# A change to a kernel

A Trainium2 kernel in raw Bass. Each change is traced through the code before it is run; then its result is given, and at the end why.

## The inputs

From the reference program:

~~~python
kernel_name = 'mk_gnn_preln_d2_gnn_r8_14eea4'
~~~

The reference program's inputs, by name, type and shape:

~~~text
x: float32 [12500, 32]
src: int32 [400000]
dst: int32 [400000]
edge_attr_32: float32 [400000, 32]
edge_attr_4: float32 [400000, 4]
edge_weight: float32 [400000]
L1_gnn_W1: float32 [32, 64]
L1_gnn_b1: float32 [64]
L1_gnn_W2: float32 [64, 256]
L1_gnn_b2: float32 [256]
L1_gnn_si_w0: float32 [8, 8]
L1_gnn_si_w1: float32 [8, 8]
~~~

## The kernel

This version passes the check below. Parts that the changes do not touch are left out, as marked.

~~~python
from contextlib import ExitStack
import concourse.bass as bass
from concourse import mybir
P = 128
G = 5
SUP = G * P
HALF = SUP // 2
WIN = 64
RING = 4
MUL = 8
D = 4 * MUL
HID = 64
BLK = MUL * MUL
WN = 4 * BLK
HV = (MUL // 2) * 3 * MUL
PEG = 3
GB = 8
JG = 4
EPS = 1e-5
F32 = mybir.dt.float32
BF16 = mybir.dt.bfloat16
I32 = mybir.dt.int32
ALU = mybir.AluOpType
ACT = mybir.ActivationFunctionType
AX = mybir.AxisListType.X
def largest_divisor(n, most):
    return max(k for k in range(1, most + 1) if n % k == 0)
def gnn_two_layers(nc, x, src_t, src_flat, dst_flat, dst_t, ew_t, sh_t, ft, w1_2, b1_2, w2_aug, si_mat, iota,
                   lane, blocks, ident, sel, out):
    N = x.shape[0]
    S = src_t.shape[0]
    T = S * G
    NP = largest_divisor(N, 125)
    J = N // NP
    GR = J // JG
    GU = largest_divisor(GR, 5)
    CH = GR // GU
    SPP = largest_divisor(S, 125)
    SK = S // SPP
    FULL = S // RING
    NWIN = -(-N // WIN)
    AW = NWIN * WIN + WIN
    NC = -(-N // (GB * P))
    KD = NC * GB * D
    assert NC * D <= 512
    assert J % JG == 0 and FULL >= 2 and GU >= 2
    def uses(r):
        return FULL + (1 if r < S % RING else 0)
    def pool_tiles(r):
        return G - 1 if r < PEG else G
    def before(b, r, k):
        return b + (r - k) // RING, (r - k) % RING
    with ExitStack() as ctx:
        def sb(name, shape, dt=F32):
            return ctx.enter_context(nc.sbuf_tensor(name, shape, dt))
        def psum(name, shape):
            return ctx.enter_context(nc.psum_tensor(name, shape, F32))
        def sem(name):
            return ctx.enter_context(nc.semaphore(name))
        def sems(name):
            return [sem(f"{name}{r}") for r in range(RING)]
        h0_dram = nc.dram_tensor("h0_table", [N, D], F32).ap()
        h1_dram = nc.dram_tensor("h1_table", [N, D], F32).ap()
        base_dram = nc.dram_tensor("base_table", [S], I32).ap()
        span_dram = nc.dram_tensor("span_table", [S], I32).ap()
        w_ps = psum("w_ps", [P, 2, 3, 512])
        hp_ps = psum("hp_ps", [P, 512])
        sc_ps = psum("sc_ps", [P, 512])
        wts_ps = [w_ps[:, q].rearrange("p k n -> p (k n)")[:, 0:G * WN].rearrange("p (g n) -> p g n", g=G)
                  for q in range(2)]
        sums_ps = sc_ps[:, 0:2 * WIN].rearrange("p (k n) -> p k n", k=2)
        total0_ps = sc_ps[0:D, 2 * WIN:3 * WIN]
        total1_ps = [w_ps[0:D, q, 2, 256:256 + WIN] for q in range(2)]
        fold_ps = w_ps[:].rearrange("p q k n -> p (q k) n")
        acc = sb("acc", [D, AW])
        x_sb = sb("x_sb", [NP, J * D])
# ... lines 77 to 85 left out
        base_row, span_row = sb("base_row", [1, S], I32), sb("span_row", [1, S], I32)
# ... lines 87 to 92 left out
        wide_dst, wide_near = sb("wide_dst", [P, G]), sb("wide_near", [P, G])
        id_sb = sb("id_sb", [P, P])
        sel_sb = sb("sel_sb", [P, 2, D])
        sums_sb = sb("sums_sb", [P, 2, WIN])
        w1_sb = sb("w1_sb", [P, P])
        b1_sb = sb("b1_sb", [P, 1])
        w2_sb = sb("w2_sb", [P, WN])
        si_raw, si_sb = sb("si_raw", [JG * D, JG * D]), sb("si_sb", [JG * D, JG * D])
        idx = sb("idx", [P, RING, G], I32)
        ew_sb = sb("ew_sb", [P, RING, G])
        z = sb("z", [P, RING, G, D])
        onehot = sb("onehot", [P, RING, G, WIN])
        ft_sb = sb("ft_sb", [P, RING, HALF])
        sh_sb = sb("sh_sb", [P, RING, G, 4])
        hid = sb("hid", [P, 2, SUP])
        coef = sb("coef", [P, G, MUL + D])
        vsh = sb("vsh", [P, G, MUL, 3])
        p011 = sb("p011", [P, G, MUL, MUL])
        t011 = sb("t011", [P, G, MUL])
        p101 = sb("p101", [P, G, MUL, 3 * MUL])
        prod1 = sb("prod1", [P, 2, G, 2 * MUL, MUL])
        prod2 = sb("prod2", [P, 2, G, P])
        parts = stage_flat[:, 0:3 * KD // 2].bitcast(BF16).rearrange("p (t c b d) -> p t c b d", t=3, c=NC, b=GB)
        flat_parts = parts.rearrange("p t c b d -> p t (c b d)")
        table = big[:, 0:KD]
# ... lines 118 to 128 left out
        cleared, ones_set, pads_set = sem("cleared"), sem("ones_set"), sem("pads_set")
# ... lines 130 to 133 left out
        res_out = sem("res_out")
        si_scaled, feat_staged, turned, turned_copied, si_done, si_added = (
            sem(n) for n in ("si_scaled", "feat_staged", "turned", "turned_copied", "si_done", "si_added"))
        idx0_in, z0_in, ew_in = sems("idx0_in"), sems("z0_in"), sems("ew_in")
        msg0_ready, sum0_ready, acc0_done = sem("msg0_ready"), sem("sum0_ready"), sem("acc0_done")
        keys_in = [sem(f"keys_in{r}") for r in range(PEG)]
        table_padded, table_in, split_act, split_dve = (
            sem(n) for n in ("table_padded", "table_in", "split_act", "split_dve"))
        key_step, pick_ready, picked, group_step = (
            sem(n) for n in ("key_step", "pick_ready", "picked", "group_step"))
        idx1_in, z1_in, sh_in, ft_in = sems("idx1_in"), sems("z1_in"), sems("sh_in"), sems("ft_in")
        hidpre_ready, hid_ready, wts_ready, wts_used = (
            sem(n) for n in ("hidpre_ready", "hid_ready", "wts_ready", "wts_used"))
        prod_step, msg1_ready, sum1_ready, sum1_copied, total1_ready, acc1_done = (
            sem(n) for n in ("prod_step", "msg1_ready", "sum1_ready", "sum1_copied", "total1_ready", "acc1_done"))
        def supertiles(eng, body, lag=0):
            for s in range(RING):
                body(0, s, s)
            with eng.Fori(1, FULL) as b:
                for r in range(RING):
                    body(b, r, None)
            for s in range(FULL * RING, S + lag):
                body(s // RING, s % RING, s)
        def groups(eng, body):
            for k in range(GU):
                body(k, k, True, 0)
            if GR > GU:
                with eng.Fori(1, GR // GU) as g:
                    for k in range(GU):
                        body(g * GU + k, k, False, g)
# ... lines 164 to 173 left out
        wide_partial, wide_copied = sem("wide_partial"), sem("wide_copied")
        def if_wide(eng):
            eng.wait_ge(span_ready, 1)
            return eng.If(eng.value_load(span_max[0:1, 0:1], min_val=0, max_val=N - 1) >= WIN)
        block = ctx.enter_context(nc.Block())
        @block.sync
        def _(sp):
# ... lines 181 to 187 left out
            def store_features(turn, dram):
                for c in range(CH):
                    sp.wait_ge(h_ready, turn * CH + c + 1)
                    cols = slice(c * J // CH * D, (c + 1) * J // CH * D)
                    sp.dma_start(dram.rearrange("(p j) d -> p (j d)", p=NP)[:, cols], big[0:NP, cols]).then_inc(h_out, 16)
# ... lines 193 to 196 left out
                def load_piece(q):
                    sp.dma_start(table[:, cuts[q] * D:cuts[q + 1] * D].rearrange("a (k d) -> a k d", d=D),
                                 h0_dram[cuts[q] * P:cuts[q + 1] * P].rearrange("(k a) d -> a k d", a=P)
                                 ).then_inc(table_in, 16)
# ... lines 201 to 215 left out
                             ).then_inc(tab_in, 16)
                load_piece(3)
            def load0(b, r, s):
                n = b * RING + r
                if s is None or s >= RING:
                    sp.wait_ge(z0_in[r], b * 16 * pool_tiles(r))
                    sp.nop(nofuse=True)
                    sp.wait_ge(msg0_ready, n - RING + 1)
                    sp.nop(nofuse=True)
                sp.dma_start(idx[:, r, :], src_t[n]).then_inc(idx0_in[r], 16)
                sp.dma_start(ew_sb[:, r, :], ew_t[n]).then_inc(ew_in[r], 16)
                if r < PEG:
                    sp.dma_start(key_in[:, r, :], src_flat[n, :, (G - 1) * P:G * P].to_broadcast([P, P])
                                 ).then_inc(keys_in[r], 16)
                if s == RING - 1:
                    load_tables()
            supertiles(sp, load0)
            def wide_loads(layer, loads):
                with if_wide(sp):
                    with sp.Fori(0, S) as n:
                        sp.wait_ge(wide_free[layer], n + 1)
                        for to, of in loads:
                            sp.dma_start(to, of[n]).then_inc(wide_in[layer], 16)
                    sp.wait_ge(wide_free[layer], S + 1)
            wide_loads(0, [(idx[:, 0, :], src_t), (ew_sb[:, 0, :], ew_t)])
            store_features(1, h1_dram)
            def load1(b, r, s):
                n = b * RING + r
                if s is not None and s < RING:
                    sp.wait_ge(z0_in[r], uses(r) * 16 * pool_tiles(r))
                else:
                    sp.wait_ge(z1_in[r], b * 16 * G)
                sp.dma_start(idx[:, r, :], src_t[n]).then_inc(idx1_in[r], 16)
                if s is None or s >= RING:
                    sp.wait_ge(hidpre_ready, n - RING + 1)
                sp.dma_start(ft_sb[0:2 * D, r, :], ft[n]).then_inc(ft_in[r], 16)
                if s is None or s >= RING:
                    sp.wait_ge(msg1_ready, n - RING + 1)
                sp.dma_start(sh_sb[:, r].rearrange("p g c -> p (g c)"), sh_t[n]).then_inc(sh_in[r], 16)
            supertiles(sp, load1)
            wide_loads(1, [(idx[:, 0, :], src_t), (ft_sb[0:2 * D, 0, :], ft), (sh_sb[:, 0].rearrange("p g c -> p (g c)"), sh_t)])
            sp.wait_ge(added[1], GR)
            sp.dma_start(out.rearrange("(p j) d -> p (j d)", p=NP), x_sb[:]).then_inc(res_out, 16)
            sp.wait_ge(res_out, 16)
        @block.gpsimd
        def _(pool):
# ... lines 262 to 265 left out
            pool.memset(hid[HID:], 0.0).then_inc(cleared, 1)
            pool.wait_ge(cleared, 3)
            pool.memset(hid[HID:HID + 1], 1.0).then_inc(ones_set, 1)
            def gathers(rows, idx_in, z_in, used, tiles):
                def gather(b, r, s):
                    n = b * RING + r
                    pool.wait_ge(idx_in[r], (b + 1) * 16)
                    if s is None or s >= RING:
                        pool.nop(nofuse=True)
                        pool.wait_ge(used, n - RING + 1)
                    pool.nop(nofuse=True)
                    for u in range(tiles(r)):
                        pool.indirect_dma_start(
                            z[:, r, u, :], None, rows,
                            bass.IndirectOffsetOnAxis(ap=idx[:, r, u:u + 1], axis=0)).then_inc(z_in[r], 16)
                return gather
            pool.wait_ge(ones_set, 1)
            pool.nop(nofuse=True)
            pool.wait_ge(h_out, 16 * CH)
            pool.memset(table[:, N // P * D:KD], 0.0).then_inc(table_padded, 1)
            supertiles(pool, gathers(h0_dram, idx0_in, z0_in, sum0_ready, pool_tiles))
            def wide_gathers(layer, rows, loads):
                with if_wide(pool):
                    with pool.Fori(0, S) as n:
                        pool.wait_ge(wide_in[layer], (n + 1) * 16 * loads)
                        pool.nop(nofuse=True)
                        for u in range(G):
                            pool.indirect_dma_start(
                                z[:, 0, u, :], None, rows,
                                bass.IndirectOffsetOnAxis(ap=idx[:, 0, u:u + 1], axis=0)).then_inc(wide_z[layer], 16)
# ... lines 296 to 310 left out
            pool.memset(acc[:], 0.0).then_inc(cleared, 1)
            pool.wait_ge(h_out, 32 * CH)
            pool.nop(nofuse=True)
            supertiles(pool, gathers(h1_dram, idx1_in, z1_in, msg1_ready, lambda r: G))
            wide_gathers(1, h1_dram, 3)
            pool_stages(1)
        @block.scalar
        def _(act):
# ... lines 319 to 361 left out
            def relu_halves(q):
                nc.scalar.activation(hid[0:HID, q, 0:HALF], hp_ps[0:HID, 0:HALF], ACT.Relu, bias=b1_sb[0:HID])
                nc.scalar.activation(hid[0:HID, q, HALF:SUP], hp_ps[HID:P, 0:HALF], ACT.Relu,
                                     bias=b1_sb[HID:P]).then_inc(hid_ready, 1)
            def copy_sums():
                return nc.scalar.activation(sums_sb[:], sums_ps, ACT.Copy)
            def relu(b, r, s):
                n = b * RING + r
                if s is None or s >= 3:
                    act.wait_ge(sum1_ready, n - 2)
                    copy_sums().then_inc(sum1_copied, 1)
                if s is not None and s >= S:
                    return
                if s == 0:
                    act.wait_ge(ones_set, 1)
                act.wait_ge(hidpre_ready, n + 1)
                if s is None or s >= 2:
                    act.wait_ge(wts_ready, n - 1)
                relu_halves(r % 2)
            supertiles(act, relu, lag=3)
            act.wait_ge(acc1_done, S)
            with if_wide(act):
                with act.Fori(0, S) as n:
# ... lines 385 to 387 left out
                    with act.Fori(0, NWIN) as w:
                        act.wait_ge(wide_partial, n * NWIN + w + 1)
                        act.nop(nofuse=True)
                        copy_sums().then_inc(wide_copied, 1)
                act.wait_ge(wide_free[1], S + 1)
            act_stages(act_staged[1], folded[1])
        @block.tensor
        def _(pe):
            def sum0(b, r, s):
                n = b * RING + r
                if s == 0:
                    pe.wait_ge(split_dve, 4)
                if r < PEG and (s is None or s < S):
                    pe.wait_ge(pick_ready, b * PEG + r + 1)
                    for blk in range(GB):
                        for t in range(3):
                            mm = pe.matmul(fold_ps[:, r, 0:NC * D], pick[r][:, blk, :], parts[:, t, :, blk, :],
                                           start=(blk == 0 and t == 0), stop=(blk == GB - 1 and t == 2))
                    mm.then_inc(picked, 1)
                if s is None or s >= 2:
                    v = (r - 2) % RING
                    pe.wait_ge(msg0_ready, n - 1)
                    if s is None or s >= 3:
                        pe.wait_ge(acc0_done, n - 2)
                    for u in range(G):
                        mm = pe.matmul(total0_ps, z[:, v, u, :], onehot[:, v, u, :],
                                       start=(u == 0), stop=(u == G - 1))
                    mm.then_inc(sum0_ready, 1)
            supertiles(pe, sum0, lag=2)
            def wide_sums(layer, before, sums):
                with if_wide(pe):
                    with pe.Fori(0, S) as n:
                        before(n)
                        with pe.Fori(0, NWIN) as w:
                            pe.wait_ge(wide_hot[layer], n * NWIN + w + 1)
                            pe.nop(nofuse=True)
                            sums(n * NWIN + w).then_inc(wide_sum[layer], 1)
# ... lines 425 to 431 left out
            def folds(layer):
                def fold(n, k, first, g):
                    pe.wait_ge(act_staged[layer], n + 1)
                    pe.wait_ge(pool_staged[layer], n + 1)
                    if not first:
                        pe.wait_ge(added[layer], n - GU + 1)
                    pe.matmul(fold_ps[0:NP, k, 0:P], stage[:, k], id_sb[:], start=True, stop=True
                              ).then_inc(folded[layer], 1)
                groups(pe, fold)
# ... lines 441 to 457 left out
            self_interaction(GR - 1, GU - 1)
            def hidden(r):
                return pe.matmul(hp_ps[:, 0:HALF], w1_sb[:], ft_sb[:, r, :], start=True, stop=True)
            def weights(q, meanwhile=lambda: None):
                for u in (4, 0, 1, 2, 3):
                    if u == 3:
                        meanwhile()
                    mm = pe.matmul(wts_ps[q][:, u, :], hid[:, q, u * P:(u + 1) * P], w2_sb[:],
                                   start=True, stop=True)
                return mm
            def window_sums(r):
                for u in range(G):
                    pe.matmul(sums_ps[:, 0, :], prod1[:, r % 2, u].rearrange("p i o -> p (i o)"),
                              onehot[:, r, u, :], start=(u == 0), stop=(u == G - 1))
                for u in range(G):
                    mm = pe.matmul(sums_ps[:, 1, :], prod2[:, r % 2, u, :], onehot[:, r, u, :],
                                   start=(u == 0), stop=(u == G - 1))
                return mm
            def product_sums(q):
                for blk in range(2):
                    mm = pe.matmul(total1_ps[q], sel_sb[:, blk, :], sums_sb[:, blk, :], start=(blk == 0), stop=(blk == 1))
                return mm
            def edge_layer(b, r, s):
                n = b * RING + r
                if s is None or s >= 3:
                    v = (r - 3) % RING
                    pe.wait_ge(msg1_ready, n - 2)
                    window_sums(v).then_inc(sum1_ready, 1)
                def totals():
                    if s is None or s >= 3:
                        pe.wait_ge(sum1_copied, n - 2)
                        if s is None or s >= 4:
                            pe.wait_ge(acc1_done, n - 3)
                        product_sums((r - 3) % 2).then_inc(total1_ready, 1)
                if s is None or 1 <= s <= S:
                    q = (r - 1) % 2
                    if s == 1:
                        pe.wait_ge(si_added, GR)
                    pe.wait_ge(hid_ready, n)
                    if s is None or s >= 3:
                        pe.wait_ge(wts_used, n - 2)
                    weights(q, totals).then_inc(wts_ready, 1)
                else:
                    totals()
                if s is None or s < S:
                    pe.wait_ge(ft_in[r], (b + 1) * 16)
                    if s is None or s >= 1:
                        pe.wait_ge(hid_ready, n)
                    hidden(r).then_inc(hidpre_ready, 1)
            supertiles(pe, edge_layer, lag=3)
            def wide_weights(n):
                pe.wait_ge(wide_in[1], (n + 1) * 48)
                pe.nop(nofuse=True)
                hidden(0).then_inc(hidpre_ready, 1)
                pe.wait_ge(hid_ready, n + S + 1)
                pe.nop(nofuse=True)
                weights(0).then_inc(wts_ready, 1)
            def wide_sums1(turn):
                window_sums(0).then_inc(wide_partial, 1)
                pe.wait_ge(wide_copied, turn + 1)
                pe.nop(nofuse=True)
                return product_sums(1)
            wide_sums(1, wide_weights, wide_sums1)
            folds(1)
        @block.vector
        def _(dve):
# ... lines 524 to 579 left out
            def tile_columns(t, n):
                return t[:, bass.ds(n * G, G)]
            def one_hots(n, r):
                return nc.vector.tensor_tensor(
                    onehot[:, r], iota_sb[:].unsqueeze(1).to_broadcast([P, G, WIN]),
                    tile_columns(rel_sb, n).unsqueeze(2).to_broadcast([P, G, WIN]), ALU.is_equal)
            def take_sums(n, s, ready, done, total_ps):
                base = dve.value_load(base_row[0:1, bass.ds(n, 1)], min_val=0, max_val=N - 1)
                dve.wait_ge(ready, n + 1)
                if s is None or s >= 1:
                    dve.wait_ge(done, n)
                at = acc[:, bass.ds(base, WIN)]
                nc.vector.tensor_tensor(at, at, total_ps, ALU.add).then_inc(done, 1)
            def make_pick(b, r, s):
                done = b * PEG + r
                dve.wait_ge(keys_in[r], (b + 1) * 16)
                nc.vector.tensor_scalar(key_in[:, r], key_in[:, r], GB * P - 1, None, ALU.bitwise_and
                                        ).then_inc(key_step, 1)
                dve.wait_ge(key_step, done * 2 + 1)
                nc.vector.tensor_scalar(key[:, r], key_in[:, r], lane_sb[:], None, ALU.subtract).then_inc(key_step, 1)
                dve.wait_ge(key_step, done * 2 + 2)
                if s is None or s >= RING:
                    dve.wait_ge(picked, b * PEG + r - PEG + 1)
                nc.vector.tensor_tensor(pick[r], key[:, r].unsqueeze(1).to_broadcast([P, GB, P]),
                                        block_sb[:].unsqueeze(2).to_broadcast([P, GB, P]), ALU.is_equal
                                        ).then_inc(pick_ready, 1)
# ... lines 606 to 620 left out
                                        ).then_inc(group_step, 1)
                dve.wait_ge(group_step, done + 4)
            def layer0(b, r, s):
                n = b * RING + r
                if r < PEG and (s is None or s < S):
                    make_pick(b, r, s)
                if s is None or 2 <= s <= S + 1:
# ... lines 628 to 635 left out
                if s is None or s >= 3:
                    if s == 3:
                        dve.wait_ge(cleared, 1)
                    take_sums(n - 3, None if s is None else s - 3, sum0_ready, acc0_done, total0_ps)
            supertiles(dve, layer0, lag=3)
            def wide_supertiles(layer, before, last_add, total_ps):
                free, stepped, hot, summed = wide_free[layer], wide_step[layer], wide_hot[layer], wide_sum[layer]
                added = wide_added[layer]
                with if_wide(dve):
                    dve.wait_ge(last_add, S)
                    dve.nop(nofuse=True)
                    dve.engine_nop().then_inc(free, 1)
                    with dve.Fori(0, S) as n:
                        dve.wait_ge(wide_z[layer], (n + 1) * 16 * G)
                        dve.nop(nofuse=True)
                        before(n)
                        rel = tile_columns(rel_sb, n)
                        nc.vector.tensor_scalar(wide_near[:], rel, float(WIN), float(2 * AW), ALU.is_lt, ALU.mult
                                                ).then_inc(stepped, 1)
                        nc.vector.tensor_tensor(wide_dst[:], rel, base_bc[:, bass.ds(n, 1)].to_broadcast([P, G]),
                                                ALU.add).then_inc(stepped, 1)
                        dve.wait_ge(stepped, n * 3 + 2)
                        nc.vector.tensor_tensor(wide_dst[:], wide_dst[:], wide_near[:], ALU.add).then_inc(stepped, 1)
                        dve.wait_ge(stepped, n * 3 + 3)
                        dve.nop(nofuse=True)
                        with dve.Fori(0, NWIN) as w:
                            turn = n * NWIN + w
                            nc.vector.tensor_tensor(
                                onehot[:, 0], iota_sb[:].unsqueeze(1).to_broadcast([P, G, WIN]),
                                wide_dst[:].unsqueeze(2).to_broadcast([P, G, WIN]), ALU.is_equal).then_inc(hot, 1)
                            dve.wait_ge(summed, turn + 1)
                            dve.nop(nofuse=True)
                            nc.vector.tensor_scalar(wide_dst[:], wide_dst[:], float(-WIN), None, ALU.add
                                                    ).then_inc(added, 1)
                            at = acc[:, bass.ds(w * WIN, WIN)]
                            nc.vector.tensor_tensor(at, at, total_ps, ALU.add).then_inc(added, 1)
                            dve.wait_ge(added, turn * 2 + 2)
                            dve.nop(nofuse=True)
                        dve.engine_nop().then_inc(free, 1)
# ... lines 675 to 681 left out
            def add_folded(layer, n, k):
                dve.wait_ge(folded[layer], n + 1)
                nc.vector.tensor_tensor(group_columns(n), group_columns(n), fold_ps[0:NP, k, 0:JG * D],
                                        ALU.add).then_inc(added[layer], 1)
# ... lines 686 to 694 left out
                                        ALU.add).then_inc(si_added, 1)
            groups(dve, add_si)
            STEPS = 6
            def products(n, r, q, meanwhile):
                def step(i):
                    dve.wait_ge(prod_step, n * STEPS + i)
                wts = wts_ps[q]
                s_in, v_in = z[:, r, :, 0:MUL], z[:, r, :, MUL:D]
                sh0, sh1 = sh_sb[:, r, :, 0:1], sh_sb[:, r, :, 1:4]
                nc.vector.tensor_tensor(vsh[:], v_in.rearrange("p g (i m) -> p g i m", m=3),
                                        sh1.unsqueeze(2).to_broadcast([P, G, MUL, 3]), ALU.mult).then_inc(prod_step, 1)
                nc.vector.tensor_tensor(coef[:, :, MUL:], z[:, r], sh0.to_broadcast([P, G, D]),
                                        ALU.mult).then_inc(prod_step, 1)
                meanwhile()
                step(1)
                nc.vector.tensor_reduce(coef[:, :, 0:MUL], vsh[:], AX, ALU.add).then_inc(prod_step, 1)
                dve.wait_ge(wts_ready, n + 1)
                nc.vector.tensor_tensor(p011[:], wts[:, :, 2 * BLK:3 * BLK].rearrange("p g (i o) -> p g i o", i=MUL),
                                        s_in.unsqueeze(3).to_broadcast([P, G, MUL, MUL]), ALU.mult).then_inc(prod_step, 1)
                step(2)
                coef_v = coef[:, :, 2 * MUL:].rearrange("p g (i m) -> p g i m", m=3)
                for m in range(3):
                    last = nc.vector.tensor_tensor(
                        p101[:, :, :, m * MUL:(m + 1) * MUL],
                        wts[:, :, 3 * BLK:].rearrange("p g (i o) -> p g i o", i=MUL),
                        coef_v[:, :, :, m:m + 1].to_broadcast([P, G, MUL, MUL]), ALU.mult)
                last.then_inc(prod_step, 1)
                step(3)
                nc.vector.tensor_tensor(
                    prod1[:, q], wts[:, :, 0:2 * BLK].rearrange("p g (i o) -> p g i o", o=MUL),
                    coef[:, :, 0:2 * MUL].unsqueeze(3).to_broadcast([P, G, 2 * MUL, MUL]),
                    ALU.mult).then_inc(wts_used, 1)
                step(4)
                nc.vector.tensor_reduce(t011[:], p011[:].rearrange("p g i o -> p g o i"), AX, ALU.add
                                        ).then_inc(prod_step, 1)
                step(5)
                nc.vector.tensor_tensor(prod2[:, q, :, 0:HV].rearrange("p g (i c) -> p g i c", i=MUL // 2),
                                        p101[:, :, 0:MUL // 2], p101[:, :, MUL // 2:], ALU.add)
                step(6)
                nc.vector.tensor_tensor(prod2[:, q, :, HV:HV + 3 * MUL].rearrange("p g (m o) -> p g m o", m=3),
                                        t011[:].unsqueeze(2).to_broadcast([P, G, 3, MUL]),
                                        sh1.unsqueeze(3).to_broadcast([P, G, 3, MUL]), ALU.mult).then_inc(msg1_ready, 1)
            def layer1(b, r, s):
                n = b * RING + r
                if s == 0:
                    dve.wait_ge(pads_set, 1)
                if s is None or s < S:
                    dve.wait_ge(z1_in[r], (b + 1) * 16 * G)
                    dve.wait_ge(sh_in[r], (b + 1) * 16)
                    products(n, r, r % 2, lambda: one_hots(n, r))
                if s is None or s >= 1:
                    if s == 1:
                        dve.wait_ge(cleared, 4)
                    take_sums(n - 1, None if s is None else s - 1, total1_ready, acc1_done, total1_ps[(r - 1) % 2])
            supertiles(dve, layer1, lag=1)
            def wide_messages1(n):
                dve.wait_ge(wide_in[1], (n + 1) * 48)
                products(n + S, 0, 0, lambda: None)
            wide_supertiles(1, wide_messages1, acc1_done, total1_ps[1])
            groups(dve, lambda n, k, first, g: add_folded(1, n, k))
def kernel(**inputs):
    import numpy as np
# ... lines 757 to 759 left out
    N, E = a["x"].shape[0], a["src"].shape[0]
    S = E // SUP
# ... lines 762 to 782 left out
    arrays = {
# ... lines 784 to 792 left out
        "iota": np.tile(np.arange(WIN, dtype=np.float32), (P, 1)),
        "lane": np.arange(P, dtype=np.float32)[:, None],
        "blocks": np.tile(np.arange(GB, dtype=np.float32) * P, (P, 1)),
# ... lines 796 to 800 left out
    for name, v in arrays.items():
        v = np.ascontiguousarray(v)
        sent[f"in_{name}"] = v
        args.append(nc.dram_tensor(f"in_{name}", v.shape, mybir.dt.from_np(v.dtype), kind="ExternalInput").ap())
    args.append(nc.dram_tensor("out_0", (N, D), F32, kind="ExternalOutput").ap())
# ... lines 806 to 809 left out
~~~

## The check

Each version is built for the chip and then run in the instruction-level simulator with its race detector on. The run must end, and the outputs must be finite and agree with the reference within bounds. A version can fail by a data race, a semaphore race, a deadlock, NaN or inf, wrong values, a read of memory that it has not written, or a refusal by the build. The simulator fills memory that was never written with NaN and refuses most reads of bytes that still belong to an earlier tile.

## Change 1, to the kernel above

~~~diff
--- before.py
+++ after.py
@@ -5,8 +5,9 @@
 G = 5
 SUP = G * P
 HALF = SUP // 2
-WIN = 64
-RING = 4
+WIN = 32
+R0 = 4
+R1 = 6
 MUL = 8
 D = 4 * MUL
 HID = 64
@@ -37,19 +38,18 @@
     CH = GR // GU
     SPP = largest_divisor(S, 125)
     SK = S // SPP
-    FULL = S // RING
     NWIN = -(-N // WIN)
     AW = NWIN * WIN + WIN
     NC = -(-N // (GB * P))
     KD = NC * GB * D
     assert NC * D <= 512
-    assert J % JG == 0 and FULL >= 2 and GU >= 2
+    assert J % JG == 0 and S // R1 >= 2 and GU >= 2
     def uses(r):
-        return FULL + (1 if r < S % RING else 0)
+        return S // R0 + (1 if r < S % R0 else 0)
     def pool_tiles(r):
         return G - 1 if r < PEG else G
     def before(b, r, k):
-        return b + (r - k) // RING, (r - k) % RING
+        return b + (r - k) // R0, (r - k) % R0
     with ExitStack() as ctx:
         def sb(name, shape, dt=F32):
             return ctx.enter_context(nc.sbuf_tensor(name, shape, dt))
@@ -57,8 +57,8 @@
             return ctx.enter_context(nc.psum_tensor(name, shape, F32))
         def sem(name):
             return ctx.enter_context(nc.semaphore(name))
-        def sems(name):
-            return [sem(f"{name}{r}") for r in range(RING)]
+        def sems(name, ring):
+            return [sem(f"{name}{r}") for r in range(ring)]
         h0_dram = nc.dram_tensor("h0_table", [N, D], F32).ap()
         h1_dram = nc.dram_tensor("h1_table", [N, D], F32).ap()
         base_dram = nc.dram_tensor("base_table", [S], I32).ap()
@@ -98,20 +98,20 @@
         b1_sb = sb("b1_sb", [P, 1])
         w2_sb = sb("w2_sb", [P, WN])
         si_raw, si_sb = sb("si_raw", [JG * D, JG * D]), sb("si_sb", [JG * D, JG * D])
-        idx = sb("idx", [P, RING, G], I32)
-        ew_sb = sb("ew_sb", [P, RING, G])
-        z = sb("z", [P, RING, G, D])
-        onehot = sb("onehot", [P, RING, G, WIN])
-        ft_sb = sb("ft_sb", [P, RING, HALF])
-        sh_sb = sb("sh_sb", [P, RING, G, 4])
+        idx = sb("idx", [P, R1, G], I32)
+        ew_sb = sb("ew_sb", [P, R0, G])
+        z = sb("z", [P, R1, G, D])
+        onehot = sb("onehot", [P, R1, G, WIN])
+        ft_sb = sb("ft_sb", [P, R1, HALF])
+        sh_sb = sb("sh_sb", [P, R1, G, 4])
         hid = sb("hid", [P, 2, SUP])
         coef = sb("coef", [P, G, MUL + D])
         vsh = sb("vsh", [P, G, MUL, 3])
         p011 = sb("p011", [P, G, MUL, MUL])
         t011 = sb("t011", [P, G, MUL])
         p101 = sb("p101", [P, G, MUL, 3 * MUL])
-        prod1 = sb("prod1", [P, 2, G, 2 * MUL, MUL])
-        prod2 = sb("prod2", [P, 2, G, P])
+        prod1 = sb("prod1", [P, 3, G, 2 * MUL, MUL])
+        prod2 = sb("prod2", [P, 3, G, P])
         parts = stage_flat[:, 0:3 * KD // 2].bitcast(BF16).rearrange("p (t c b d) -> p t c b d", t=3, c=NC, b=GB)
         flat_parts = parts.rearrange("p t c b d -> p t (c b d)")
         table = big[:, 0:KD]
@@ -134,26 +134,27 @@
         res_out = sem("res_out")
         si_scaled, feat_staged, turned, turned_copied, si_done, si_added = (
             sem(n) for n in ("si_scaled", "feat_staged", "turned", "turned_copied", "si_done", "si_added"))
-        idx0_in, z0_in, ew_in = sems("idx0_in"), sems("z0_in"), sems("ew_in")
+        idx0_in, z0_in, ew_in = (sems(n, R0) for n in ("idx0_in", "z0_in", "ew_in"))
         msg0_ready, sum0_ready, acc0_done = sem("msg0_ready"), sem("sum0_ready"), sem("acc0_done")
         keys_in = [sem(f"keys_in{r}") for r in range(PEG)]
         table_padded, table_in, split_act, split_dve = (
             sem(n) for n in ("table_padded", "table_in", "split_act", "split_dve"))
         key_step, pick_ready, picked, group_step = (
             sem(n) for n in ("key_step", "pick_ready", "picked", "group_step"))
-        idx1_in, z1_in, sh_in, ft_in = sems("idx1_in"), sems("z1_in"), sems("sh_in"), sems("ft_in")
+        idx1_in, z1_in, sh_in, ft_in = (sems(n, R1) for n in ("idx1_in", "z1_in", "sh_in", "ft_in"))
         hidpre_ready, hid_ready, wts_ready, wts_used = (
             sem(n) for n in ("hidpre_ready", "hid_ready", "wts_ready", "wts_used"))
-        prod_step, msg1_ready, sum1_ready, sum1_copied, total1_ready, acc1_done = (
-            sem(n) for n in ("prod_step", "msg1_ready", "sum1_ready", "sum1_copied", "total1_ready", "acc1_done"))
-        def supertiles(eng, body, lag=0):
-            for s in range(RING):
+        prod_step, msg1_ready, sum1_ready, sum1_copied, acc1_done = (
+            sem(n) for n in ("prod_step", "msg1_ready", "sum1_ready", "sum1_copied", "acc1_done"))
+        def supertiles(eng, ring, body, lag=0):
+            full = S // ring
+            for s in range(ring):
                 body(0, s, s)
-            with eng.Fori(1, FULL) as b:
-                for r in range(RING):
+            with eng.Fori(1, full) as b:
+                for r in range(ring):
                     body(b, r, None)
-            for s in range(FULL * RING, S + lag):
-                body(s // RING, s % RING, s)
+            for s in range(full * ring, S + lag):
+                body(s // ring, s % ring, s)
         def groups(eng, body):
             for k in range(GU):
                 body(k, k, True, 0)
@@ -216,20 +217,20 @@
                              ).then_inc(tab_in, 16)
                 load_piece(3)
             def load0(b, r, s):
-                n = b * RING + r
-                if s is None or s >= RING:
+                n = b * R0 + r
+                if s is None or s >= R0:
                     sp.wait_ge(z0_in[r], b * 16 * pool_tiles(r))
                     sp.nop(nofuse=True)
-                    sp.wait_ge(msg0_ready, n - RING + 1)
+                    sp.wait_ge(msg0_ready, n - R0 + 1)
                     sp.nop(nofuse=True)
                 sp.dma_start(idx[:, r, :], src_t[n]).then_inc(idx0_in[r], 16)
                 sp.dma_start(ew_sb[:, r, :], ew_t[n]).then_inc(ew_in[r], 16)
                 if r < PEG:
                     sp.dma_start(key_in[:, r, :], src_flat[n, :, (G - 1) * P:G * P].to_broadcast([P, P])
                                  ).then_inc(keys_in[r], 16)
-                if s == RING - 1:
+                if s == R0 - 1:
                     load_tables()
-            supertiles(sp, load0)
+            supertiles(sp, R0, load0)
             def wide_loads(layer, loads):
                 with if_wide(sp):
                     with sp.Fori(0, S) as n:
@@ -240,19 +241,19 @@
             wide_loads(0, [(idx[:, 0, :], src_t), (ew_sb[:, 0, :], ew_t)])
             store_features(1, h1_dram)
             def load1(b, r, s):
-                n = b * RING + r
-                if s is not None and s < RING:
+                n = b * R1 + r
+                if s is None or s >= R1:
+                    sp.wait_ge(z1_in[r], b * 16 * G)
+                elif r < R0:
                     sp.wait_ge(z0_in[r], uses(r) * 16 * pool_tiles(r))
-                else:
-                    sp.wait_ge(z1_in[r], b * 16 * G)
                 sp.dma_start(idx[:, r, :], src_t[n]).then_inc(idx1_in[r], 16)
-                if s is None or s >= RING:
-                    sp.wait_ge(hidpre_ready, n - RING + 1)
+                if s is None or s >= R1:
+                    sp.wait_ge(hidpre_ready, n - R1 + 1)
                 sp.dma_start(ft_sb[0:2 * D, r, :], ft[n]).then_inc(ft_in[r], 16)
-                if s is None or s >= RING:
-                    sp.wait_ge(msg1_ready, n - RING + 1)
+                if s is None or s >= R1:
+                    sp.wait_ge(msg1_ready, n - R1 + 1)
                 sp.dma_start(sh_sb[:, r].rearrange("p g c -> p (g c)"), sh_t[n]).then_inc(sh_in[r], 16)
-            supertiles(sp, load1)
+            supertiles(sp, R1, load1)
             wide_loads(1, [(idx[:, 0, :], src_t), (ft_sb[0:2 * D, 0, :], ft), (sh_sb[:, 0].rearrange("p g c -> p (g c)"), sh_t)])
             sp.wait_ge(added[1], GR)
             sp.dma_start(out.rearrange("(p j) d -> p (j d)", p=NP), x_sb[:]).then_inc(res_out, 16)
@@ -266,13 +267,13 @@
             pool.memset(hid[HID:], 0.0).then_inc(cleared, 1)
             pool.wait_ge(cleared, 3)
             pool.memset(hid[HID:HID + 1], 1.0).then_inc(ones_set, 1)
-            def gathers(rows, idx_in, z_in, used, tiles):
+            def gathers(ring, rows, idx_in, z_in, used, tiles):
                 def gather(b, r, s):
-                    n = b * RING + r
+                    n = b * ring + r
                     pool.wait_ge(idx_in[r], (b + 1) * 16)
-                    if s is None or s >= RING:
+                    if s is None or s >= ring:
                         pool.nop(nofuse=True)
-                        pool.wait_ge(used, n - RING + 1)
+                        pool.wait_ge(used, n - ring + 1)
                     pool.nop(nofuse=True)
                     for u in range(tiles(r)):
                         pool.indirect_dma_start(
@@ -283,7 +284,7 @@
             pool.nop(nofuse=True)
             pool.wait_ge(h_out, 16 * CH)
             pool.memset(table[:, N // P * D:KD], 0.0).then_inc(table_padded, 1)
-            supertiles(pool, gathers(h0_dram, idx0_in, z0_in, sum0_ready, pool_tiles))
+            supertiles(pool, R0, gathers(R0, h0_dram, idx0_in, z0_in, sum0_ready, pool_tiles))
             def wide_gathers(layer, rows, loads):
                 with if_wide(pool):
                     with pool.Fori(0, S) as n:
@@ -311,7 +312,7 @@
             pool.memset(acc[:], 0.0).then_inc(cleared, 1)
             pool.wait_ge(h_out, 32 * CH)
             pool.nop(nofuse=True)
-            supertiles(pool, gathers(h1_dram, idx1_in, z1_in, msg1_ready, lambda r: G))
+            supertiles(pool, R1, gathers(R1, h1_dram, idx1_in, z1_in, msg1_ready, lambda r: G))
             wide_gathers(1, h1_dram, 3)
             pool_stages(1)
         @block.scalar
@@ -366,9 +367,9 @@
             def copy_sums():
                 return nc.scalar.activation(sums_sb[:], sums_ps, ACT.Copy)
             def relu(b, r, s):
-                n = b * RING + r
-                if s is None or s >= 3:
-                    act.wait_ge(sum1_ready, n - 2)
+                n = b * R1 + r
+                if s is None or s >= 4:
+                    act.wait_ge(sum1_ready, n - 3)
                     copy_sums().then_inc(sum1_copied, 1)
                 if s is not None and s >= S:
                     return
@@ -378,7 +379,7 @@
                 if s is None or s >= 2:
                     act.wait_ge(wts_ready, n - 1)
                 relu_halves(r % 2)
-            supertiles(act, relu, lag=3)
+            supertiles(act, R1, relu, lag=4)
             act.wait_ge(acc1_done, S)
             with if_wide(act):
                 with act.Fori(0, S) as n:
@@ -394,7 +395,7 @@
         @block.tensor
         def _(pe):
             def sum0(b, r, s):
-                n = b * RING + r
+                n = b * R0 + r
                 if s == 0:
                     pe.wait_ge(split_dve, 4)
                 if r < PEG and (s is None or s < S):
@@ -405,7 +406,7 @@
                                            start=(blk == 0 and t == 0), stop=(blk == GB - 1 and t == 2))
                     mm.then_inc(picked, 1)
                 if s is None or s >= 2:
-                    v = (r - 2) % RING
+                    v = (r - 2) % R0
                     pe.wait_ge(msg0_ready, n - 1)
                     if s is None or s >= 3:
                         pe.wait_ge(acc0_done, n - 2)
@@ -413,7 +414,7 @@
                         mm = pe.matmul(total0_ps, z[:, v, u, :], onehot[:, v, u, :],
                                        start=(u == 0), stop=(u == G - 1))
                     mm.then_inc(sum0_ready, 1)
-            supertiles(pe, sum0, lag=2)
+            supertiles(pe, R0, sum0, lag=2)
             def wide_sums(layer, before, sums):
                 with if_wide(pe):
                     with pe.Fori(0, S) as n:
@@ -465,12 +466,12 @@
                     mm = pe.matmul(wts_ps[q][:, u, :], hid[:, q, u * P:(u + 1) * P], w2_sb[:],
                                    start=True, stop=True)
                 return mm
-            def window_sums(r):
+            def window_sums(r, v):
                 for u in range(G):
-                    pe.matmul(sums_ps[:, 0, :], prod1[:, r % 2, u].rearrange("p i o -> p (i o)"),
+                    pe.matmul(sums_ps[:, 0, :], prod1[:, v, u].rearrange("p i o -> p (i o)"),
                               onehot[:, r, u, :], start=(u == 0), stop=(u == G - 1))
                 for u in range(G):
-                    mm = pe.matmul(sums_ps[:, 1, :], prod2[:, r % 2, u, :], onehot[:, r, u, :],
+                    mm = pe.matmul(sums_ps[:, 1, :], prod2[:, v, u, :], onehot[:, r, u, :],
                                    start=(u == 0), stop=(u == G - 1))
                 return mm
             def product_sums(q):
@@ -478,33 +479,34 @@
                     mm = pe.matmul(total1_ps[q], sel_sb[:, blk, :], sums_sb[:, blk, :], start=(blk == 0), stop=(blk == 1))
                 return mm
             def edge_layer(b, r, s):
-                n = b * RING + r
-                if s is None or s >= 3:
-                    v = (r - 3) % RING
-                    pe.wait_ge(msg1_ready, n - 2)
-                    window_sums(v).then_inc(sum1_ready, 1)
-                def totals():
-                    if s is None or s >= 3:
-                        pe.wait_ge(sum1_copied, n - 2)
-                        if s is None or s >= 4:
-                            pe.wait_ge(acc1_done, n - 3)
-                        product_sums((r - 3) % 2).then_inc(total1_ready, 1)
-                if s is None or 1 <= s <= S:
-                    q = (r - 1) % 2
-                    if s == 1:
-                        pe.wait_ge(si_added, GR)
-                    pe.wait_ge(hid_ready, n)
-                    if s is None or s >= 3:
-                        pe.wait_ge(wts_used, n - 2)
-                    weights(q, totals).then_inc(wts_ready, 1)
-                else:
-                    totals()
+                n = b * R1 + r
+                q = (r - 1) % 2
                 if s is None or s < S:
                     pe.wait_ge(ft_in[r], (b + 1) * 16)
                     if s is None or s >= 1:
                         pe.wait_ge(hid_ready, n)
                     hidden(r).then_inc(hidpre_ready, 1)
-            supertiles(pe, edge_layer, lag=3)
+                if s == 1:
+                    pe.wait_ge(si_added, GR)
+                if s is None or 1 <= s <= S:
+                    pe.wait_ge(hid_ready, n)
+                if s is None or 3 <= s <= S + 2:
+                    pe.wait_ge(wts_used, n - 2)
+                if s == S + 3:
+                    pe.wait_ge(acc1_done, S - 2)
+                def total():
+                    if s is None or s >= 4:
+                        pe.wait_ge(sum1_copied, n - 3)
+                        return product_sums(q)
+                if s is None or 1 <= s <= S:
+                    weights(q, total).then_inc(wts_ready, 1)
+                elif s > S:
+                    total().then_inc(wts_ready, 1)
+                if s is None or 3 <= s <= S + 2:
+                    v = (r - 3) % R1
+                    pe.wait_ge(msg1_ready, n - 2)
+                    window_sums(v, v % 3).then_inc(sum1_ready, 1)
+            supertiles(pe, R1, edge_layer, lag=4)
             def wide_weights(n):
                 pe.wait_ge(wide_in[1], (n + 1) * 48)
                 pe.nop(nofuse=True)
@@ -513,10 +515,10 @@
                 pe.nop(nofuse=True)
                 weights(0).then_inc(wts_ready, 1)
             def wide_sums1(turn):
-                window_sums(0).then_inc(wide_partial, 1)
+                window_sums(0, 0).then_inc(wide_partial, 1)
                 pe.wait_ge(wide_copied, turn + 1)
                 pe.nop(nofuse=True)
-                return product_sums(1)
+                return product_sums(0)
             wide_sums(1, wide_weights, wide_sums1)
             folds(1)
         @block.vector
@@ -583,13 +585,13 @@
                 return nc.vector.tensor_tensor(
                     onehot[:, r], iota_sb[:].unsqueeze(1).to_broadcast([P, G, WIN]),
                     tile_columns(rel_sb, n).unsqueeze(2).to_broadcast([P, G, WIN]), ALU.is_equal)
-            def take_sums(n, s, ready, done, total_ps):
-                base = dve.value_load(base_row[0:1, bass.ds(n, 1)], min_val=0, max_val=N - 1)
-                dve.wait_ge(ready, n + 1)
+            def first_column(n):
+                return dve.value_load(base_row[0:1, bass.ds(n, 1)], min_val=0, max_val=N - 1)
+            def take_sums(n, s, base, done, total_ps):
                 if s is None or s >= 1:
                     dve.wait_ge(done, n)
                 at = acc[:, bass.ds(base, WIN)]
-                nc.vector.tensor_tensor(at, at, total_ps, ALU.add).then_inc(done, 1)
+                return nc.vector.tensor_tensor(at, at, total_ps, ALU.add).then_inc(done, 1)
             def make_pick(b, r, s):
                 done = b * PEG + r
                 dve.wait_ge(keys_in[r], (b + 1) * 16)
@@ -598,7 +600,7 @@
                 dve.wait_ge(key_step, done * 2 + 1)
                 nc.vector.tensor_scalar(key[:, r], key_in[:, r], lane_sb[:], None, ALU.subtract).then_inc(key_step, 1)
                 dve.wait_ge(key_step, done * 2 + 2)
-                if s is None or s >= RING:
+                if s is None or s >= R0:
                     dve.wait_ge(picked, b * PEG + r - PEG + 1)
                 nc.vector.tensor_tensor(pick[r], key[:, r].unsqueeze(1).to_broadcast([P, GB, P]),
                                         block_sb[:].unsqueeze(2).to_broadcast([P, GB, P]), ALU.is_equal
@@ -621,7 +623,7 @@
                                         ).then_inc(group_step, 1)
                 dve.wait_ge(group_step, done + 4)
             def layer0(b, r, s):
-                n = b * RING + r
+                n = b * R0 + r
                 if r < PEG and (s is None or s < S):
                     make_pick(b, r, s)
                 if s is None or 2 <= s <= S + 1:
@@ -636,8 +638,10 @@
                 if s is None or s >= 3:
                     if s == 3:
                         dve.wait_ge(cleared, 1)
-                    take_sums(n - 3, None if s is None else s - 3, sum0_ready, acc0_done, total0_ps)
-            supertiles(dve, layer0, lag=3)
+                    base = first_column(n - 3)
+                    dve.wait_ge(sum0_ready, n - 2)
+                    take_sums(n - 3, None if s is None else s - 3, base, acc0_done, total0_ps)
+            supertiles(dve, R0, layer0, lag=3)
             def wide_supertiles(layer, before, last_add, total_ps):
                 free, stepped, hot, summed = wide_free[layer], wide_step[layer], wide_hot[layer], wide_sum[layer]
                 added = wide_added[layer]
@@ -695,7 +699,7 @@
                                         ALU.add).then_inc(si_added, 1)
             groups(dve, add_si)
             STEPS = 6
-            def products(n, r, q, meanwhile):
+            def products(n, r, q, v, ready, one_hot, take):
                 def step(i):
                     dve.wait_ge(prod_step, n * STEPS + i)
                 wts = wts_ps[q]
@@ -705,10 +709,10 @@
                                         sh1.unsqueeze(2).to_broadcast([P, G, MUL, 3]), ALU.mult).then_inc(prod_step, 1)
                 nc.vector.tensor_tensor(coef[:, :, MUL:], z[:, r], sh0.to_broadcast([P, G, D]),
                                         ALU.mult).then_inc(prod_step, 1)
-                meanwhile()
+                one_hot()
                 step(1)
                 nc.vector.tensor_reduce(coef[:, :, 0:MUL], vsh[:], AX, ALU.add).then_inc(prod_step, 1)
-                dve.wait_ge(wts_ready, n + 1)
+                dve.wait_ge(wts_ready, ready)
                 nc.vector.tensor_tensor(p011[:], wts[:, :, 2 * BLK:3 * BLK].rearrange("p g (i o) -> p g i o", i=MUL),
                                         s_in.unsqueeze(3).to_broadcast([P, G, MUL, MUL]), ALU.mult).then_inc(prod_step, 1)
                 step(2)
@@ -719,38 +723,45 @@
                         wts[:, :, 3 * BLK:].rearrange("p g (i o) -> p g i o", i=MUL),
                         coef_v[:, :, :, m:m + 1].to_broadcast([P, G, MUL, MUL]), ALU.mult)
                 last.then_inc(prod_step, 1)
+                take()
                 step(3)
                 nc.vector.tensor_tensor(
-                    prod1[:, q], wts[:, :, 0:2 * BLK].rearrange("p g (i o) -> p g i o", o=MUL),
+                    prod1[:, v], wts[:, :, 0:2 * BLK].rearrange("p g (i o) -> p g i o", o=MUL),
                     coef[:, :, 0:2 * MUL].unsqueeze(3).to_broadcast([P, G, 2 * MUL, MUL]),
                     ALU.mult).then_inc(wts_used, 1)
                 step(4)
                 nc.vector.tensor_reduce(t011[:], p011[:].rearrange("p g i o -> p g o i"), AX, ALU.add
                                         ).then_inc(prod_step, 1)
                 step(5)
-                nc.vector.tensor_tensor(prod2[:, q, :, 0:HV].rearrange("p g (i c) -> p g i c", i=MUL // 2),
+                nc.vector.tensor_tensor(prod2[:, v, :, 0:HV].rearrange("p g (i c) -> p g i c", i=MUL // 2),
                                         p101[:, :, 0:MUL // 2], p101[:, :, MUL // 2:], ALU.add)
                 step(6)
-                nc.vector.tensor_tensor(prod2[:, q, :, HV:HV + 3 * MUL].rearrange("p g (m o) -> p g m o", m=3),
+                nc.vector.tensor_tensor(prod2[:, v, :, HV:HV + 3 * MUL].rearrange("p g (m o) -> p g m o", m=3),
                                         t011[:].unsqueeze(2).to_broadcast([P, G, 3, MUL]),
                                         sh1.unsqueeze(3).to_broadcast([P, G, 3, MUL]), ALU.mult).then_inc(msg1_ready, 1)
             def layer1(b, r, s):
-                n = b * RING + r
+                n = b * R1 + r
+                q = r % 2
                 if s == 0:
                     dve.wait_ge(pads_set, 1)
+                if s == 3:
+                    dve.wait_ge(cleared, 4)
+                base = first_column(n - 3) if s is None or s >= 3 else None
+                def take():
+                    if base is not None:
+                        take_sums(n - 3, None if s is None else s - 3, base, acc1_done, total1_ps[q])
                 if s is None or s < S:
                     dve.wait_ge(z1_in[r], (b + 1) * 16 * G)
                     dve.wait_ge(sh_in[r], (b + 1) * 16)
-                    products(n, r, r % 2, lambda: one_hots(n, r))
-                if s is None or s >= 1:
-                    if s == 1:
-                        dve.wait_ge(cleared, 4)
-                    take_sums(n - 1, None if s is None else s - 1, total1_ready, acc1_done, total1_ps[(r - 1) % 2])
-            supertiles(dve, layer1, lag=1)
+                    products(n, r, q, r % 3, n + 1, lambda: one_hots(n, r), take)
+                else:
+                    dve.wait_ge(wts_ready, n + 1)
+                    take()
+            supertiles(dve, R1, layer1, lag=3)
             def wide_messages1(n):
                 dve.wait_ge(wide_in[1], (n + 1) * 48)
-                products(n + S, 0, 0, lambda: None)
-            wide_supertiles(1, wide_messages1, acc1_done, total1_ps[1])
+                products(n + S, 0, 0, 0, n + S + 4, lambda: None, lambda: None)
+            wide_supertiles(1, wide_messages1, acc1_done, total1_ps[0])
             groups(dve, lambda n, k, first, g: add_folded(1, n, k))
 def kernel(**inputs):
     import numpy as np
~~~

### Trace

1. Hunks in order.
 - WIN 64→32; RING splits into R0=4 (layer 0) and R1=6 (layer 1). This alters `onehot`, `sums_ps`, `total0_ps`, `total1_ps`, NWIN, AW.
 - `FULL` goes; `uses`, `before` and `sems` take a ring.
 - idx, z, onehot, ft_sb and sh_sb get 6 slots; prod1 and prod2 get 3.
 - `total1_ready` goes; `supertiles` takes a ring.
 - sync: load0, load1. gpsimd: gathers.
 - scalar: the sums copy lags 4, waiting `sum1_ready >= n-3`.
 - tensor: edge_layer is reordered to hidden, weights with the totals of n-4, then window_sums of n-3.
 - vector: take_sums moves into products with lag 3; wide paths use total 0.

2. Space. onehot: 4·5·64·4 = 5120 B before, 6·5·32·4 = 3840 B after. z grows 1280 B, ft_sb 2·320·4 = 2560 B, idx 40 B, sh_sb 160 B. prod1 grows 5·128·4 = 2560 B, prod2 the same. sums_sb shrinks 256 B, iota 128 B. Net growth is near 7,500 B, less the fall in acc. The total cannot be formed from the printed lines.

3. PSUM. sums_ps occupies columns 0:64 of sc_ps, total0 64:96; total1[q] is at bank 2 of half q, columns 256:288. Weights fill 5·256 = 1280 fp32 columns = banks 0, 1 and the first 256 of bank 2. Tile u=4 therefore shares bank 2 with total1[q]. `weights` issues u=4 first, then 0,1,2, then total, then 3.

4. Layer 1 tensor order at s: hidden(n), wait `hid_ready >= n`, `wts_used >= n-2`, weights(n-1) into q=(n-1)%2, total for n-4 into total1_ps[q], window_sums(n-3). Since n-4 has parity n, while n-1 has the opposite parity to n: (n-4)%2 = n%2, (n-1)%2 = (n+1)%2. The bank used is q=(n-1)%2. Does the vector side agree? At step m the vector uses q=m%2 and takes sums of m-3; with m=n-1 that is n-4 in total1_ps[(n-1)%2]. The two agree, and R1=6 is even, so r%2 equals n%2.

5. Is take ordered after the total? Vector step m waits `wts_ready >= m+1`, which the final matmul of weights(m) increments, after total in program order; the Trainium skill's tensor page states matmuls complete in program order. The first take is at m=3 and reads tile 0; PE at n=4 has `s >= 4` and does the total. Agreement.

6. Bank 2 hazards: PE at n writes u=4 of half (n-1)%2 and total there. Previous readers in vector step n-3: p011, p101, take, prod1. `wts_used >= n-2` means the prod1 of step n-3 has completed. Does prod1's completion cover take, issued just before it? The same vector engine takes its instructions in strict FIFO. Take reads total1 and completes before prod1 if completion is in order; the skill's vector page describes a drain in which the next op does not start until the pipe empties, while warning of read-after-write. The PE write waits on prod1's semaphore, a later instruction on the same queue. p011 and p101 had the same cover before. In-order completion closes it.

7. Accumulator: take waits `acc1_done >= n` with n passed as m-3, so the take of tile 3 needs 3 earlier increments; s=0 skips. `cleared >= 4` at s=3, before the first take. Then `add` on acc is serial. base is loaded before products through a register; base_row is loaded earlier, and layer 0 read it too. Closed.

8. window_sums(n-3) after weights(n-1): waits `msg1_ready >= n-2`, so tile n-3 is complete. Vector step n-3 needs `wts_ready >= n-2`, given at PE step n-2. No cycle there. sums_ps overwritten by window_sums(n-3) requires the copy of tile n-4. PE at step n waited `sum1_copied >= n-3` in total: tiles 0..n-4 copied. Good; at s=3 there is none earlier. sums_sb: the copy of tile n-3 by ACT at step n+1 waits `sum1_ready >= n-2`, and window_sums(n-3) follows the total reading tile n-4 in PE order. Covered.

9. ACT step n: copy of tile n-4 after `sum1_ready >= n-3`, that is, PE step n-1's end. Then `hidpre_ready >= n+1` from PE step n's start; relu waits `wts_ready >= n-1`, i.e. weights(n-2) in PE step n-1. PE hidden(n) waits `hid_ready >= n`. PE step n then waits for the copy, which precedes relu(n). PE step n+1 waits hid_ready n+1. No cycle. hid[q] overwritten by relu(n) was read by weights(n-2): covered.

10. prod slots: step m writes prod1[m%3], read by window_sums(m-3) at PE step m. Vector step m waits `wts_ready >= m+1`, produced at PE step m+1, after window_sums(m-3). prod1 and prod2 writes follow that wait. 6%3=0, so r%3 is n%3. onehot[m%6] is written before that wait: reader is window_sums(m-6) at PE step m-3; the vector engine had waited `wts_ready >= m` in step m-1, from PE step m, later. Closed. The prod2 pad (columns HV+24..127): HV=96, 96+24=120, so columns 120:128 must be set in three slots; the setting line is under unprinted code (`pads_set`). sel_sb multiplies it. If it is a whole-tile memset `prod2[...]`, it covers slot 2.

11. Loads. load1 first trip: r<4 waits z0 uses; slots 4,5 have no predecessor in layer 0. idx slots 0..3 match R0. z slots: pool's gather for layer 1 follows h_out 32·CH, after layer 0 finished. Onehot reuse in layer 0 to 1: layer 0's folds precede. Later trips: z1_in[r] ≥ b·80, gather waits `msg1_ready >= n-5`, tile n-6 complete. ft: `hidpre_ready >= n-5`. sh: `msg1_ready >= n-5`. ft_sb rows 2D:P are cleared in an unprinted memset, `ft_sb[2*D:]` possibly; slots 4,5 would be covered by a whole slice. D=32, so 2D=64 rows are loaded and 64 others hold zeros.

12. Tail. S+lag=S+4 trips from PE. s=S: weights(S-1), window_sums(S-3). s=S+1: `wts_used >= S-1`, total of S-3, increments wts_ready to S+1; window_sums(S-2). s=S+2: `wts_used >= S`, total S-2 to wts_ready S+2; window_sums(S-1). s=S+3: `acc1_done >= S-2`, total S-1 into half (S+2)%2; previous user there is total from PE step S+1 (tile S-3), and S-2 dones cover tiles 0..S-3. wts_ready S+3. Vector tail s=S,S+1,S+2 waits S+1,S+2,S+3: matches. At s=S+2 total goes to half (S+1)%2, prior take of tile S-4 in step S-1, covered by wts_used S.
 Wide: weights(0) makes wts_ready n+S+4; `products` waits that. prod_step base n+S fits 6 per tile.
 Wide relu waits are partly unprinted.

13. Short S: if S%6 makes full·6 ≤ 4, the assertion prevents it. Layer 0 loop with R0 is unchanged; total0 and its waits are the same. WIN=32 needs a span below 32 or the wide path: `>= WIN` uses the name, so both lead to right sums. AW gives room: base up to N-1, plus 32, ≤ NWIN·32+32.

14. GpSimd memset and `stage` aliases: acc of fewer columns; stage_columns is unprinted. iota array follows WIN. Semaphores: plus 8, minus 1, so the count rises but the printed names number roughly 130.

15. Weighing: the riskiest new access is PE's overwrite of total1_ps[q], closed by `pe.wait_ge(wts_used, n - 2)` with take placed before prod1 on the vector queue. The pads for the third prod slot rest on left-out lines. No fault was reached, so the forecast is a pass.

Verdict before the run: it passes the check (chance of passing: 77 in 100).

### Result

The version passed the check. It also gave the right result on a Trainium2 chip.

## Why change 1 passed

A near version failed with a data race:

~~~text
PsumBankConflict: PSUM bank conflict (core 0): PE WRITE(sc_ps) and the earlier Activation READ(sc_ps) both use PSUM bank 7, partitions 0-31, and nothing orders them: the earlier instruction is Activation instruction #141 and engine PE is only synchronized with Activation instructions through #140.
Prior Instruction I-1481 : ACT Activation wait:S[sum1_ready]>=1 out=[dt.float32@sums_sb_set:[[128, 128], [1, 64]]] in=[dt.float32@sc_ps_set:[[512, 128], [1, 64]], 0, 1, 0] func=ActivationFunctionType.Copy  update:S[sum1_copied]++1
[cut]
~~~

From that version to this one (the hunks that bear on the fault; 11 others are left out):

~~~diff
--- before.py
+++ after.py
@@ -70,7 +69,7 @@
         wts_ps = [w_ps[:, q].rearrange("p k n -> p (k n)")[:, 0:G * WN].rearrange("p (g n) -> p g n", g=G)
                   for q in range(2)]
-        sums_ps = [sc_ps[:, 2 * q * WIN:2 * (q + 1) * WIN].rearrange("p (k n) -> p k n", k=2) for q in range(2)]
-        total0_ps = sc_ps[0:D, 4 * WIN:5 * WIN]
-        total1_ps = [sc_ps[0:D, (4 + t) * WIN:(5 + t) * WIN] for t in range(TOT)]
+        sums_ps = sc_ps[:, 0:2 * WIN].rearrange("p (k n) -> p k n", k=2)
+        total0_ps = sc_ps[0:D, 2 * WIN:3 * WIN]
+        total1_ps = [w_ps[0:D, q, 2, 256:256 + WIN] for q in range(2)]
         fold_ps = w_ps[:].rearrange("p q k n -> p (q k) n")
         acc = sb("acc", [D, AW])
@@ -366,13 +365,11 @@
                 nc.scalar.activation(hid[0:HID, q, HALF:SUP], hp_ps[HID:P, 0:HALF], ACT.Relu,
                                      bias=b1_sb[HID:P]).then_inc(hid_ready, 1)
-            def copy_sums(q):
-                return nc.scalar.activation(sums_sb[:, q], sums_ps[q], ACT.Copy)
+            def copy_sums():
+                return nc.scalar.activation(sums_sb[:], sums_ps, ACT.Copy)
             def relu(b, r, s):
                 n = b * R1 + r
                 if s is None or s >= 4:
                     act.wait_ge(sum1_ready, n - 3)
-                    if s is None or s >= 6:
-                        act.wait_ge(total1_ready, n - 5)
-                    copy_sums(r % 2).then_inc(sum1_copied, 1)
+                    copy_sums().then_inc(sum1_copied, 1)
                 if s is not None and s >= S:
                     return
@@ -463,23 +460,26 @@
             def hidden(r):
                 return pe.matmul(hp_ps[:, 0:HALF], w1_sb[:], ft_sb[:, r, :], start=True, stop=True)
-            def weights(q):
-                for u in range(G):
+            def weights(q, meanwhile=lambda: None):
+                for u in (4, 0, 1, 2, 3):
+                    if u == 3:
+                        meanwhile()
                     mm = pe.matmul(wts_ps[q][:, u, :], hid[:, q, u * P:(u + 1) * P], w2_sb[:],
                                    start=True, stop=True)
                 return mm
-            def window_sums(r, v, q):
+            def window_sums(r, v):
                 for u in range(G):
-                    pe.matmul(sums_ps[q][:, 0, :], prod1[:, v, u].rearrange("p i o -> p (i o)"),
+                    pe.matmul(sums_ps[:, 0, :], prod1[:, v, u].rearrange("p i o -> p (i o)"),
                               onehot[:, r, u, :], start=(u == 0), stop=(u == G - 1))
                 for u in range(G):
-                    mm = pe.matmul(sums_ps[q][:, 1, :], prod2[:, v, u, :], onehot[:, r, u, :],
+                    mm = pe.matmul(sums_ps[:, 1, :], prod2[:, v, u, :], onehot[:, r, u, :],
                                    start=(u == 0), stop=(u == G - 1))
                 return mm
-            def product_sums(q, t):
+            def product_sums(q):
                 for blk in range(2):
-                    mm = pe.matmul(total1_ps[t], sel_sb[:, blk, :], sums_sb[:, q, blk, :], start=(blk == 0), stop=(blk == 1))
+                    mm = pe.matmul(total1_ps[q], sel_sb[:, blk, :], sums_sb[:, blk, :], start=(blk == 0), stop=(blk == 1))
                 return mm
             def edge_layer(b, r, s):
                 n = b * R1 + r
+                q = (r - 1) % 2
                 if s is None or s < S:
                     pe.wait_ge(ft_in[r], (b + 1) * 16)
@@ -487,23 +487,24 @@
                         pe.wait_ge(hid_ready, n)
                     hidden(r).then_inc(hidpre_ready, 1)
+                if s == 1:
+                    pe.wait_ge(si_added, GR)
                 if s is None or 1 <= s <= S:
-                    if s == 1:
-                        pe.wait_ge(si_added, GR)
                     pe.wait_ge(hid_ready, n)
-                    if s is None or s >= 3:
-                        pe.wait_ge(wts_used, n - 2)
-                    weights((r - 1) % 2).then_inc(wts_ready, 1)
+                if s is None or 3 <= s <= S + 2:
+                    pe.wait_ge(wts_used, n - 2)
+                if s == S + 3:
+                    pe.wait_ge(acc1_done, S - 2)
+                def total():
+                    if s is None or s >= 4:
+                        pe.wait_ge(sum1_copied, n - 3)
+                        return product_sums(q)
+                if s is None or 1 <= s <= S:
+                    weights(q, total).then_inc(wts_ready, 1)
+                elif s > S:
+                    total().then_inc(wts_ready, 1)
                 if s is None or 3 <= s <= S + 2:
                     v = (r - 3) % R1
                     pe.wait_ge(msg1_ready, n - 2)
-                    if s is None or s >= 5:
-                        pe.wait_ge(sum1_copied, n - 4)
-                    window_sums(v, v % 3, v % 2).then_inc(sum1_ready, 1)
-                if s is None or s >= 4:
-                    v = (r - 4) % R1
-                    pe.wait_ge(sum1_copied, n - 3)
-                    if s is None or s >= 4 + TOT:
-                        pe.wait_ge(acc1_done, n - 3 - TOT)
-                    product_sums(v % 2, v % TOT).then_inc(total1_ready, 1)
+                    window_sums(v, v % 3).then_inc(sum1_ready, 1)
             supertiles(pe, R1, edge_layer, lag=4)
             def wide_weights(n):
~~~

The near version broke at PSUM bank 7. `sc_ps` holds `sums_ps`, which PE writes in `window_sums` and ACT reads in `copy_sums`.

In the near version `sums_ps` was two column ranges of that one bank, and the wait in front of `window_sums` was `pe.wait_ge(sum1_copied, n - 4)`, only from s=5. At s=4 PE had waited `hid_ready >= 4`, which relu of tile 3 meets, and ACT issues that before the first copy. So `window_sums` of tile 1 could write while ACT read tile 0. The message names the ACT side, the Copy with `S[sum1_ready]>=1`, #141 with PE synchronized through #140; the printed code leaves only that `window_sums` for the PE side, since the `product_sums` after it waits `sum1_copied >= n - 3`.

Here `total` runs inside `weights`, before `window_sums`, and holds `pe.wait_ge(sum1_copied, n - 3)`: at s=4 that is 1, so the copy of tile 0 is complete. The skill's PSUM page gives the rule: two engines on one bank and quadrant collide even at disjoint columns.

The layer 1 totals also left bank 7 for `w_ps`. There DVE's take, issued before the product that raises `wts_used`, is covered by `pe.wait_ge(wts_used, n - 2)` (at s=S+3 by `pe.wait_ge(acc1_done, S - 2)`), and the take itself waits `wts_ready`, raised after the total.

The trace in hindsight. Step 8 decided it: `sum1_copied >= n-3` is met before `window_sums` reuses the bank. Step 15 ranked the `wts_used` reuse as riskiest instead; that too is closed by steps 5 and 6.

Step 1 is loose: only `sems` takes a ring as an argument, while `uses` and `before` are bound to `R0`. Step 14 is false: "the printed names number roughly 130". The printed declarations after the change give 71 semaphores, and about 26 more are used without a printed declaration.

The `prod2` pads in step 10, the `ft_sb` rows in step 11 and the wide relu waits in step 12 rested on left-out lines. The pass settles the pads and `ft_sb` rows for the tested input; whether the wide branch ran is not shown. The space total in step 2 was left open, and the build accepted it.

To carry over. When a pipeline change reorders PE's writes and another engine's copy of a PSUM buffer, check that PE waits for the last copy from that bank, not merely from that column range, before its next write there.
